# A change to a kernel

A Trainium2 kernel in raw Bass. Each change is traced through the code before it is run; then its result is given, and at the end why.

## The inputs

From the reference program:

~~~python
kernel_name = 'mk_xattn_ffn_d2_seqx_r4_99bfd0'
~~~

The reference program's inputs, by name, type and shape:

~~~text
x: float32 [8, 256, 256]
ctx_1024: float32 [8, 256, 256]
L0_xattn_in_proj_w: float32 [768, 256]
L0_xattn_in_proj_b: float32 [768]
L0_xattn_out_w: float32 [256, 256]
L0_xattn_out_b: float32 [256]
L0_ffn_router_w: float32 [16, 256]
L0_ffn_gate_up_w: float32 [16, 256, 512]
L0_ffn_down_w: float32 [16, 256, 256]
L0_ffn_shared_gate_w: float32 [512, 256]
L0_ffn_shared_up_w: float32 [512, 256]
L0_ffn_shared_down_w: float32 [256, 512]
L1_xattn_Wq: float32 [256, 256]
L1_xattn_bq: float32 [256]
L1_xattn_Wk: float32 [256, 256]
L1_xattn_bk: float32 [256]
L1_xattn_Wv: float32 [256, 256]
L1_xattn_bv: float32 [256]
L1_xattn_Wo: float32 [256, 256]
L1_xattn_bo: float32 [256]
L1_ffn_W_router: float32 [256, 8]
L1_ffn_b_router: float32 [8]
L1_ffn_W1: float32 [8, 256, 1024]
L1_ffn_b1: float32 [8, 1024]
L1_ffn_W2: float32 [8, 1024, 256]
L1_ffn_b2: float32 [8, 256]
~~~

## The kernel

This version passes the check below. Parts that the changes do not touch are left out, as marked.

~~~python
from contextlib import ExitStack
import concourse.bass as bass
from concourse import mybir
def xattn_moe_program(nc, a, out):
    F32, BF16, F16 = mybir.dt.float32, mybir.dt.bfloat16, mybir.dt.float16
    U32, I32 = mybir.dt.uint32, mybir.dt.int32
    ALU, ACT, AX = mybir.AluOpType, mybir.ActivationFunctionType, mybir.AxisListType
    ds = bass.ds
    P = 128
    N, D = a["x"].shape
    T = N // P
    KD = D // P
    TC = 4
    CW = TC * P
    NC = T // TC
# ... lines 16 to 23 left out
    SCALE = float(HD) ** -0.5
    EPS = 1e-5
    V1 = HD + 1
    KV = [1, 2]
    NE = [16, 8]
    NS = [47, 39]
    QUAD = 4
    SPREAD = [[0, 1, 3, 4, 4], [0, 2, 3, 4, 5, 7, 8]]
    GROUPS = NC
    SH = 512
    SHB = SH // P
    UPW = [512, 1024]
    HK = [2, 8]
    WCOL = [KD * UPW[l] + HK[l] * D for l in range(2)]
    PIECES = 16
    PER = [PIECES // e for e in NE]
    PCOL = [WCOL[l] // PER[l] for l in range(2)]
    WS = 64.0
    HS = [64.0, 1.0]
    PASSES = [(0, 0), (1, 0), (0, 1)]
    assert all(s * P >= 2 * N + (e - 1) * (P - 1) for s, e in zip(NS, NE))
    STEPS = lambda n: [1 << i for i in range((n - 1).bit_length())]
    ctx = ExitStack()
    with ctx:
        def sb(name, shape, dt=F32):
            return ctx.enter_context(nc.sbuf_tensor(name, shape, dt))
        def sem(name):
            return ctx.enter_context(nc.semaphore(name))
        def dram(name, shape, dt):
# ... lines 53 to 59 stand in the diff
        iota_e = consts[:, 3 * P:3 * P + 16]
        iota_c = consts[:, 3 * P + 16:3 * P + 32]
        iota_s = consts[:, 3 * P + 32:3 * P + 32 + 48]
        arena = sb("arena", [P, 38656])
        k_stack, q_stack = (arena[:, w:w + 8192].bitcast(F16).rearrange("p (h t) -> p h t", h=H // 2) for w in (0, 8192))
        k_parts, q_parts = ([arena[:, w + 1024 * u:w + 1024 * (u + 1)].bitcast(F16).rearrange("p (s m t) -> p s m t", s=PARTS, m=KD)
                             for u in range(2)] for w in (16384, 18432))
        arena2, arena3, arena4 = arena[:, 24576:28672], arena[:, 28672:33024], arena[:, 33024:38656]
        xn_all = [[arena[:, w + 1024 * c:w + 1024 * (c + 1)].rearrange("p (t d) -> p t d", t=TC) for c in range(NC)] for w in (16384, 12288)]
        EARLY = (NC - 1) * TC
        early_stats = arena[:, 20992:20992 + 6 * EARLY].rearrange("p (t n) -> p t n", n=6)
        early_mean_var = arena[:, 21088:21088 + 2 * EARLY].rearrange("p (t n) -> p t n", n=2)
        early_var, early_std, early_rstd = (arena[:, 21120 + 16 * i:21120 + 16 * i + EARLY] for i in range(3))
        wts_bytes = arena[:, :].bitcast(mybir.dt.uint8)
        wts = [arena[:, 0:PIECES * PCOL[l]].bitcast(F16).rearrange("p (q c) -> p q c", c=PCOL[l]) for l in range(2)]
        INV_AT = [16896, 8192]
        inv_col = [arena[:, w:w + 2048].bitcast(F16).rearrange("p (i b) -> p i b", b=P) for w in INV_AT]
        inv_one = [arena[:, w + 2048:w + 2048 + T * S].bitcast(F16).rearrange("p (i s) -> p i s", s=S) for w, S in zip(INV_AT, NS)]
        inv_two = [arena[:, w + 2048 + T * S:w + 2048 + 3 * T * S].bitcast(F16).rearrange("p (i v s) -> p i v s", v=2, s=S)
                   for w, S in zip(INV_AT, NS)]
        y_got = [arena[:, w:w + 2 * TC * D].rearrange("p (i t d) -> p i t d", i=2, t=TC) for w in (20480, 22528, 33024, 36608)]
        probs = [arena2[:, 1024 * i:1024 * (i + 1)] for i in range(4)]
        sh_hid = [arena2[:, 2048 * u:2048 * (u + 1)].rearrange("p (m t) -> p m t", m=SHB) for u in range(2)]
        v_all = arena3[:, 0:T * H * V1].rearrange("p (t h c) -> p t h c", t=T, h=H)
        xs = [[arena3[:, 1024 * c + 512 * part:1024 * c + 512 * (part + 1)].bitcast(F16).rearrange("p (k t) -> p k t", k=KD)
               for part in range(2)] for c in range(NC)]
        ctxT = arena2[:, 0:4096].rearrange("p (k t) -> p k t", k=KD)
        bvo = sb("bvo", [P, 2, D])
        att = sb("att", [P, D])
# ... lines 89 to 100 left out
        y_rows = [arena4[:, 4608 + 256 * u:4864 + 256 * u] for u in range(4)]
        RESULTS = [4, 2]
# ... lines 103 to 115 left out
        att_w = sb("att_w", [P, 4, KD, D])
# ... lines 117 to 123 left out
        up_home = sb("up_home", [P, 2, KD, D])
# ... lines 125 to 129 left out
        bqk_raw, bqk = sb("bqk_raw", [P, 2, KD]), sb("bqk", [P, 2, KD])
        far = arena4[0:16, 3072:3584].bitcast(F16)
        stats = sb("stats", [P, TC, 6])
        mean_var = sb("mean_var", [P, TC, 2])
        var_eps, std, rstd = (sb(n, [P, TC]) for n in ("var_eps", "std", "rstd"))
        neg_max = [sb(f"neg_max{u}", [P, H]) for u in range(2)]
        neg_maxT = sb("neg_maxT", [H, P], F16)
        att_raw = arena[:, 20480:20992]
        inv_den = sb("inv_den", [P, H, 1])
        logits = sb("logits", [P, T, 16])
        top = sb("top", [P, T, 8])
        top_i = sb("top_i", [P, T, 8], U32)
        idx_f = sb("idx_f", [P, 2, T, 1])
        scratch = [arena[:, 16896:19456], arena[:, 14336:16384]]
        hots = [[scratch[l][:, T * NE[l] * i:T * NE[l] * (i + 1)] for i in range(6)] for l in range(2)]
        over2 = [scratch[l][:, T * NE[l] * 6:(T * 6 + 16) * NE[l]].rearrange("p (e c) -> p e c", c=16) for l in range(2)]
        tiles_e, end0, end1, base = (sb(n, [P, 16]) for n in ("tiles_e", "end0", "end1", "base"))
        slot_f = sb("slot_f", [P, 2, T])
        slot = sb("slot", [P, 2, T], I32)
        le2 = [scratch[l][:, (T * 6 + 16) * NE[l]:(T * 6 + 16 + NS[l]) * NE[l]].rearrange("p (s e) -> p s e", e=NE[l]) for l in range(2)]
        exp_f = sb("exp_f", [P, 48])
        expert = sb("expert", [P, 48], I32)
        packed_f = sb("packed_f", [P, 48])
        packed = sb("packed", [P, 48], I32)
        gates = sb("gates", [P, T, 2])
        gap = sb("gap", [P, T])
        iota_b, pcol = sb("iota_b", [P, P], F16), sb("pcol", [P, 1])
        minus = sb("minus", [P, P], F16)
        inv_val = sb("inv_val", [P, 2 * T, 2], F16)
        gate_two = sb("gate_two", [P, 2 * T, 2], F16)
        tile_col = sb("tile_col", [P, 2, 2 * T], I32)
        pad = [sb(f"pad{l}", [P, 48]) for l in range(2)]
        at_f = sb("at_f", [P, 48])
        get_i, put_i = sb("get_i", [P, 48], I32), sb("put_i", [P, 48], I32)
        slot_gate = sb("slot_gate", [P, 48])
        bank = ctx.enter_context(nc.psum_tensor("bank", [P, 8, 512], F32))
        trT = bank[:, 0:2]
        kP, vP, qP = bank[:, 2:4], bank[:, 4:6], bank[:, 6:8]
        mx = [bank[:, 0], bank[:, 1]]
        sc = [bank[:, 2:4], bank[:, 4:6]]
        attP, misc = bank[:, 6], bank[:, 7]
        spare = bank[:, 4]
        rP = [bank[:, 6], bank[:, 7]]
        trR = bank[:, 4:6]
        posP, cntP = bank[:, 4], bank[:, 5]
        invP, gateP = cntP, posP
        sgP, suP = [bank[:, 0], bank[:, 1]], [bank[:, 2], bank[:, 3]]
        sdP = bank[:, 6:8]
        lowP = [bank[:, 0:2], bank[:, 2:4]]
        upP = [bank[:, 2 * u:2 * u + 2] for u in range(2)]
        yP = [bank[:, 4 + u, 0:D] for u in range(2)]
        rowsTP = [bank[:, 6 + u, 0:D] for u in range(2)]
        once = {n: sem(n) for n in ("consts_in", "ones_set", "far_set", "far_in", "w_in", "wqk_in", "wqk_ready", "gates_ready", "cnt_mm", "iota_ready", "bias_step", "sum_in")}
        x_in = [sem(f"x_in{c}") for c in range(min(NC, 2))]
        def block_sems(l):
            names = """var_ready sd_ready xn_ready bo_added k_mm v_mm tr_mm q_mm k_hi xT_ready q_hi
                kparts_ready qparts_ready v_ready chunk_step
                max_mm max_read nmt_mm nm_ready shift_in sc_mm exp_done pv_mm raw_ready ott_mm norm_step
                norm_done at_mm atT_ready op_mm x_att
                r_mm lg_ready xn_kept
                step routed
                w_hi w_lo xt_mm rows_hi rowsT_ready up_mm hid_a hidT_ready dn_mm y_ready x_ffn""".split()
            s = {n: sem(f"{n}_{l}") for n in names}
# ... lines 193 to 200 left out
            for n in ("rows_in",) + (("b1_in", "b2_in") if l else ("gathered",)):
                s[n] = [sem(f"{n}{u}_{l}") for u in range(2)]
            s["y_stored"] = [sem(f"y_stored{u}_{l}") for u in range(RESULTS[l])]
            return s
        B = [block_sems(l) for l in range(2)]
# ... lines 206 to 218 left out
        def after(eng, s, count):
            if not (isinstance(count, int) and count <= 0):
                eng.wait_ge(s, count)
# ... lines 222 to 270 left out
        def load_piece0(queue, q):
            first, e = KD * UPW[0], ORDER[0][q]
            queue.dma_start(staged[0][q][:, 0:first].rearrange("p (k n) -> p k n", k=KD),
                            a["exp_up0"][e].rearrange("(k p) n -> p k n", p=P)).then_inc(B[0]["w_staged"][q % 3], 16)
            queue.dma_start(staged[0][q][:, first:WCOL[0]].rearrange("p (k n) -> p k n", k=HK[0]),
                            a["exp_dn0"][e].rearrange("(k p) n -> p k n", p=P)).then_inc(B[0]["w_staged"][q % 3], 16)
        W_IN, WQK_IN = 5 * 16, 3 * 16
        def load_attention_weights(queue, l):
            s = B[l]
            w = a[f"att_w{l}"].rearrange("(q p) n -> p q n", p=P)
            queue.dma_start(att_w[:, 0:2].rearrange("p w k n -> p (w k) n"), w[:, 0:2 * KD]).then_inc(once["wqk_in"], 16)
            for g in range(2):
                queue.dma_start(bqk_raw[64 * g:64 * g + 64].rearrange("p b m -> p (b m)"),
                                a[f"bqk{l}"][64 * g:64 * g + 64].rearrange("(s r) c -> r s c", s=4)).then_inc(once["wqk_in"], 16)
            queue.dma_start(att_w[:, 2:4].rearrange("p w k n -> p (w k) n"), w[:, 2 * KD:4 * KD]).then_inc(once["w_in"], 16)
            for i in range(2):
                queue.dma_start(bvo[:, i], a[f"bvo{l}"][i:i + 1, :].to_broadcast([P, D])).then_inc(once["w_in"], 16)
            queue.dma_start(router_w[:, :, 0:NE[l]],
                            a[f"router_w{l}"].rearrange("(k p) e -> p k e", p=P)).then_inc(once["w_in"], 16)
            queue.dma_start(router_b[:, 0:NE[l]], a[f"router_b{l}"].to_broadcast([P, NE[l]])).then_inc(once["w_in"], 16)
        COUNTED, INVERTED = [2, 4], [3, 5]
        GATED = 6
        by_token = lambda x, c: x.rearrange("(t p) d -> p t d", p=P)[:, c * TC:(c + 1) * TC]
        block = ctx.enter_context(nc.Block())
        @block.sync
        def _(sp):
            def project(l):
                s = B[l]
                sp.wait_ge(once["far_set"], l + 1)
# ... lines 300 to 306 stand in the diff
                else:
                    for c in range(NC - 1):
                        keys(0, c)
                        queries(0, c)
                        if c == 0:
                            for raw, name in ((sh_gate, "sh_gate"), (sh_up, "sh_up")):
                                sp.dma_start(raw, a[name].rearrange("(k p) n -> p k n", p=P)).then_inc(sh["w_in"], 16)
            def keys(l, c):
                s = B[l]
                sp.wait_ge(s["kparts_ready"], c + 1)
                stack(sp, k_stack, k_parts[c % 2], c, 1, s["k_in"][c % 2])
            def queries(l, c):
                s = B[l]
                sp.wait_ge(s["qparts_ready"], c + 1)
                stack(sp, q_stack, q_parts[c % 2], c, 0, s["q_in"][c % 2])
            def attend(l):
                s = B[l]
                if l == 0:
                    for i in range(T):
                        place_shift(sp, 0, i)
                        if i == 1:
                            keys(0, NC - 1)
                        if i == 2:
                            queries(0, NC - 1)
                        if i == 5:
                            sp.wait_ge(s["q_mm"], NC)
                            sp.wait_ge(sh["w_in"], 2 * 16)
                            sp.dma_start(sh_down, a["sh_down"].rearrange("(k p) n -> p k n", p=P)).then_inc(sh["w_in"], 16)
                        if 6 <= i < 9:
# ... lines 336 to 362 left out
                s = B[1]
                if STAGE1[q] == "p8":
                    stacked(sp, s["k_in"], NC - 1)
                    stacked(sp, s["q_in"], NC - 1)
                if STAGE1[q] in ("p14", "p15"):
                    sp.wait_ge(s["pv_mm"], 2 * T)
                if STAGE1[q] == "t":
                    sp.wait_ge(s["r_mm"], NC)
                if STAGE1[q] == "w":
                    sp.wait_ge(s["op_mm"], T)
                if STAGE1[q] in STAGE1[:q]:
                    low_done(sp, max(e for e in range(q) if STAGE1[e] == STAGE1[q]))
                if LANDED1[q] != "ahead" and LANDED1[q] in LANDED1[:q]:
                    sp.wait_ge(s["w_staged"][LANDED1[q]], 16 * LANDED1[:q].count(LANDED1[q]))
                r = ORDER[1][q]
                w, k = (a["exp_up1"], KD) if r % 2 == 0 else (a["exp_dn1"], HK[1])
                sp.dma_start(staged[1][q].rearrange("p (k n) -> p k n", k=k),
                             w[r // 2].rearrange("(k p) n -> p k n", p=P)).then_inc(s["w_staged"][LANDED1[q]], 16)
            def load_biases():
                s, S = B[1], NS[1]
                sp.wait_ge(s["routed"], 3)
                def step(i, u):
                    e = sp.value_load(expert[0:1, ds(i, 1)], min_val=0, max_val=NE[1] - 1)
                    after(sp, s["hid_a"], (i - 1) * 2)
                    sp.dma_start(b1_col[u], a["exp_b1"][ds(e, 1)].rearrange("o p k -> p (o k)")).then_inc(s["b1_in"][u], 16)
                    after(sp, s["y_ready"], i - 1)
                    sp.dma_start(b2_row[u], a["exp_b2"][ds(e, 1)].to_broadcast([P, D])).then_inc(s["b2_in"][u], 16)
                in_all_pairs(sp, S, step)
            def load_context(l, lo, hi):
# ... lines 392 to 402 stand in the diff
            load_context(0, 0, 1)
            load_x(0)
            sp.dma_start(consts[:], a["consts"]).then_inc(once["consts_in"], 16)
            load_context(0, 1, NC)
            for c in range(1, NC):
                load_x(c)
            for l in range(2):
                project(l)
                attend(l)
                if l == 0:
                    load_weights0()
                    sp.wait_ge(sh["gu_mm"], NC * SHB * 2)
# ... lines 415 to 421 stand in the diff
                    load_biases()
            for u in range(2):
                sp.wait_ge(B[1]["y_stored"][u], (NS[1] + 1 - u) // 2 * 16)
        @block.tensor
        def _(pe):
            mm, tr = nc.tensor.matmul, nc.tensor.transpose
            def keep_running(to, n, cols):
                for _ in range(n):
                    mm(to[:, 0:cols], ident, consts[:, 0:cols], start=True, stop=True)
            def project(l):
                s = B[l]
                wq, wk = wqk[l][:, 0], wqk[l][:, 1]
                pe.wait_ge(once["wqk_ready"], (l + 1) * 2)
                def keys(c):
                    if l:
                        pe.wait_ge(s["ctx_in"][0], NC * 16)
                    else:
                        pe.wait_ge(s["ctx_in"][min(c, 1)], 16 if c == 0 else (NC - 1) * 16)
                    after(pe, s["kparts_ready"], c)
                    for m in range(KD):
                        for k in range(KD):
                            last = mm(kP[:, m], wk[:, k, m * P:(m + 1) * P], ctxT[:, k, c * CW:(c + 1) * CW], start=k == 0, stop=k == KD - 1)
                    last.then_inc(s["k_mm"], 1)
                def turn_tokens(c, u):
                    if l == 0 and c == NC - 1:
                        pe.wait_ge(s["xT_ready"], c)
                        keep_running(trT[:, 0], 3, 3 * P)
                    pe.wait_ge(s["xn_ready"], c + 1)
                    after(pe, s["xT_ready"], c)
# ... lines 451 to 454 left out
                def values(c):
                    after(pe, s["v_ready"], c)
                    for t in range(TC):
                        for k in range(KD):
                            last = mm(vP[:, t // 2, (t % 2) * D:(t % 2 + 1) * D], ctxT[:, k, c * CW + t * P:c * CW + (t + 1) * P], wv[:, k],
# ... lines 460 to 470 left out
                def output_bias():
# ... lines 472 to 476 left out
                    for k in range(KD):
                        last = mm(bank[:, 6, 0:D], att[:, k * P:(k + 1) * P], wo[:, k], start=k == 0, stop=k == KD - 1)
                    last.then_inc(once["bias_step"], 1)
                if l == 0:
# ... lines 481 to 484 left out
                    pe.wait_ge(once["iota_ready"], 2)
# ... lines 486 to 500 left out
                else:
                    keys(0)
                    output_bias()
                    pe.wait_ge(B[0]["y_ready"], NS[0])
# ... lines 505 to 546 left out
            def attend(l):
# ... lines 548 to 611 left out
                def project_out(i):
                    pe.wait_ge(s["atT_ready"], i + 1)
                    for k in range(KD):
                        last = mm(misc[:, 0:D], attT[:, k], wo[:, k], start=k == 0, stop=k == KD - 1)
# ... lines 616 to 696 left out
            def invert(l):
                s, S = B[l], NS[l]
# ... lines 699 to 728 left out
            def shared_down(c, u):
# ... lines 730 to 734 left out
                for t in range(TC):
                    for k in range(SHB):
                        last = mm(sdP[:, t // 2, (t % 2) * D:(t % 2 + 1) * D], sh_hid[u][:, k, t * P:(t + 1) * P], sh_down[:, k],
                                  start=k == 0, stop=k == SHB - 1)
                last.then_inc(sh["d_mm"], 1)
            def experts(l):
                s, S = B[l], NS[l]
# ... lines 742 to 762 left out
                def find_second(e, k):
                    for part in range(2):
                        pe.lower_ap(wts_bytes[:, ds(e + place_of(1, part, k * D), 2 * D)].bitcast(F16))
# ... lines 766 to 802 left out
                def may_finish(i):
                    after(pe, s["y_ready"], i - 1)
                    pe.wait_ge(s["hidT_ready"], (i + 1) * (4 if l else 2))
                def second_product(e, u, n):
                    k, (w, x) = n // len(PASSES), PASSES[n % len(PASSES)]
                    last = mm(yP[u], hidT[u][x][:, k], weights(e, 1, w, k * D, D), start=n == 0, stop=n == n_second - 1)
                    if n == n_second - 1:
                        last.then_inc(s["dn_mm"], 1)
# ... lines 811 to 879 left out
        def _(act):
# ... lines 881 to 887 left out
            def project(l):
# ... lines 889 to 916 left out
                def output_bias():
                    act.wait_ge(once["bias_step"], l * 5 + 1)
                    fn(att[:], bank[:, 7, 0:D], ACT.Copy).then_inc(once["bias_step"], 1)
# ... lines 920 to 961 left out
            def attend(l):
# ... lines 963 to 987 left out
                def copy_attention(i):
                    act.wait_ge(s["at_mm"], i + 1)
                    after(act, s["op_mm"], i)
                    fn(attT[:].rearrange("p k t -> p (k t)"), misc[:, 0:D], ACT.Copy).then_inc(s["atT_ready"], 1)
# ... lines 992 to 1093 left out
            def experts0():
                s, S = B[0], NS[0]
# ... lines 1096 to 1102 left out
                def gate(i, u):
                    act.wait_ge(s["up_mm"], 2 * i + 1)
                    after(act, s["hid_v"], i - 1)
                    fn(gate_act[u], upP[u][:, 0, 0:D], ACT.Silu, scale=1 / WS).then_inc(s["hid_a"], 1)
# ... lines 1107 to 1110 left out
            def experts1():
                s, S = B[1], NS[1]
# ... lines 1113 to 1140 left out
        def _(dve):
# ... lines 1142 to 1144 left out
            def normalise(l, c, u, chain, n, free):
# ... lines 1146 to 1151 left out
                v.tensor_scalar(var_eps[:], mean_var[:, :, 1], EPS, None, ALU.add).then_inc(B[l]["var_ready"], 1)
# ... lines 1153 to 1155 left out
                for t in range(TC):
                    last = v.tensor_scalar(xn[u][:, t], x_res[:, ds(c * TC + t, 1)].rearrange("p o d -> p (o d)"),
                                           mean_var[:, t, 0:1], rstd[:, t:t + 1], ALU.subtract, ALU.mult)
                last.then_inc(B[l]["xn_ready"], 1)
            def project(l):
                s = B[l]
                def cut_rest(parts, f, bias, s_ready):
                    for m in range(KD):
                        last = v.scalar_tensor_tensor(out=parts[:, 1, m], in0=f[:, m], scalar=bias[:, m:m + 1], in1=parts[:, 0, m],
                                                      op0=ALU.add, op1=ALU.subtract)
# ... lines 1166 to 1182 left out
                def output_bias():
                    dve.wait_ge(once["bias_step"], l * 5 + 3)
                    v.tensor_tensor(bvo[:, 1], bank[:, 6, 0:D], bvo[:, 1], ALU.add).then_inc(once["bias_step"], 1)
# ... lines 1186 to 1224 left out
            def keep_first(l):
                dve.wait_ge(B[l]["nmt_mm"], 1)
                v.tensor_scalar(neg_maxT[:], mx[0][0:H, 0:P], 1 / SHIFT, None, ALU.mult).then_inc(B[l]["nm_ready"], 1)
            def attend(l):
# ... lines 1229 to 1238 left out
                def keep_maxima(i):
                    dve.wait_ge(s["nmt_mm"], i + 1)
                    after(dve, s["shift_in"], i * 2 * 16)
                    v.tensor_scalar(neg_maxT[:], misc[0:H, 0:P], 1 / SHIFT, None, ALU.mult).then_inc(s["nm_ready"], 1)
                def divide(i):
# ... lines 1244 to 1248 left out
                    v.tensor_tensor(att[:].rearrange("p (h d) -> p h d", h=H), sums[:, :, 0:HD],
                                    inv_den[:].to_broadcast([P, H, HD]), ALU.mult).then_inc(s["norm_done"], 1)
                def add(i):
                    dve.wait_ge(s["op_mm"], i + 1)
                    x = x_res[:, ds(i, 1)].rearrange("p o d -> p (o d)")
                    v.tensor_tensor(x, misc[:, 0:D], x, ALU.add).then_inc(s["x_att"], 1)
                chain = routing[l]
                def step(i, u):
# ... lines 1257 to 1267 left out
                    if not first:
                        add(i - 1)
# ... lines 1270 to 1279 left out
                    if left == 1:
# ... lines 1281 to 1285 left out
                        v.tensor_scalar(early_var, early_mean_var[:, :, 1], EPS, None, ALU.add).then_inc(s["var_ready"], 1)
# ... lines 1287 to 1299 left out
                def apply(c, of, r):
                    for t in range(TC):
                        last = v.tensor_scalar(xn_all[l][c][:, t], x_res[:, c * TC + t], of[:, t, 0:1], r[:, t:t + 1], ALU.subtract, ALU.mult)
# ... lines 1303 to 1305 left out
                add(T - 1)
# ... lines 1307 to 1313 left out
                v.tensor_scalar(var_eps[:], mean_var[:, :, 1], EPS, None, ALU.add).then_inc(s["var_ready"], 1)
# ... lines 1315 to 1317 left out
            def route(l):
                s, E = B[l], NE[l]
                chain = routing[l]
                def step(c, u):
# ... lines 1322 to 1329 left out
                    v.tensor_tensor(logits[:, ds(c * TC, TC), 0:E], rP[u][:, 0:TC * E].rearrange("p (t e) -> p t e", t=TC),
                                    router_b[:, 0:E].rearrange("p (o e) -> p o e", o=1).to_broadcast([P, TC, E]),
                                    ALU.add).then_inc(s["lg_ready"], 1)
# ... lines 1333 to 1340 left out
            def dispatch(l):
                s, E, S = B[l], NE[l], NS[l]
# ... lines 1343 to 1358 left out
                v.tensor_tensor(h1, over_t(iota_e[:, 0:E]), idx_f[:, 0].to_broadcast([P, T, E]), ALU.is_equal)
                chain.then(v.tensor_tensor(h2, over_t(iota_e[:, 0:E]), idx_f[:, 1].to_broadcast([P, T, E]), ALU.is_equal))
                v.tensor_tensor(ha, h1, h2, ALU.add).then_inc(s["routed"], 1)
# ... lines 1362 to 1370 left out
                for d in STEPS(T):
                    v.tensor_copy(dst[:, 0:d], src[:, 0:d])
                    chain.then(v.tensor_tensor(dst[:, d:T], src[:, d:T], src[:, 0:T - d], ALU.add))
# ... lines 1374 to 1379 left out
                chain.then(v.reduce_sum(tiles_e[:, 0:E], over[:, 0:E], axis=AX.X))
                src, dst = tiles_e, end0
                for d in STEPS(E):
                    v.tensor_copy(dst[:, 0:d], src[:, 0:d])
                    chain.then(v.tensor_tensor(dst[:, d:E], src[:, d:E], src[:, 0:E - d], ALU.add))
# ... lines 1385 to 1388 left out
                chain.then(v.tensor_tensor(le[:, 0:S, 0:E], end[:, 0:E].rearrange("p (o e) -> p o e", o=1).to_broadcast([P, S, E]),
                                           iota_s[:, 0:S].rearrange("p (s o) -> p s o", o=1).to_broadcast([P, S, E]), ALU.is_le))
                chain.then(v.reduce_sum(exp_f[:, 0:S], le[:, 0:S, 0:E], axis=AX.X))
                chain.then(v.tensor_scalar(exp_f[:, 0:S], exp_f[:, 0:S], float(E - 1), None, ALU.min))
                v.tensor_copy(expert[:, 0:S], exp_f[:, 0:S])
                chain.then(v.tensor_copy(packed_f[:, 0:S], exp_f[:, 0:S]))
                for k in range(1, QUAD + 2):
                    chain.then(v.scalar_tensor_tensor(out=packed_f[:, 0:S - k], in0=exp_f[:, k:S], scalar=float(E ** k),
                                                      in1=packed_f[:, 0:S - k], op0=ALU.mult, op1=ALU.add))
# ... lines 1398 to 1405 left out
                chain.then(v.tensor_scalar(base[:, 0:E], base[:, 0:E], float(P), None, ALU.mult))
                chain.then(v.tensor_tensor(other, run, cn, ALU.subtract))
                chain.then(v.tensor_tensor(other, other, over_t(base[:, 0:E]), ALU.add))
                chain.then(v.tensor_tensor(other, posP[:, 0:T * E].rearrange("p (t e) -> p t e", t=T), other, ALU.add))
                for i, h in enumerate((h1, h2)):
                    chain.then(v.tensor_tensor(cn, h, other, ALU.mult))
                    chain.then(v.reduce_sum(slot_f[:, i], cn, axis=AX.X))
                v.tensor_copy(slot[:], slot_f[:]).then_inc(s["routed"], 1)
                if l == 1:
# ... lines 1415 to 1418 left out
                    chain.then(v.tensor_scalar(slot_f[:, 0], gap[:], 1.0, None, ALU.add))
                    chain.then(v.reciprocal(gates[:, :, 0], slot_f[:, 0]))
                    chain.then(v.tensor_tensor(gates[:, :, 1], gates[:, :, 0], gap[:], ALU.mult))
# ... lines 1422 to 1428 left out
                    v.reduce_sum(slot_gate[:, 0:S], gateP[:, 0:2 * S].rearrange("p (v s) -> p s v", v=2), axis=AX.X).then_inc(s["routed"], 1)
            def inverse_values(l, values):
                n, S = 2 * T, NS[l]
                return v.tensor_tensor(inv_two[l], inv_one[l].rearrange("p i (o s) -> p i o s", o=1).to_broadcast([P, n, 2, S]),
                                       values[:].rearrange("p i (v o) -> p i v o", o=1).to_broadcast([P, n, 2, S]), ALU.mult)
            def inverse(l):
                s, chain, n, S = B[l], own[l], 2 * T, NS[l]
                dve.wait_ge(s["routed"], 3)
                flat = slot[:].rearrange("p i t -> p (i t)")
                v.tensor_scalar(tile_col[:, 0], flat, 7, None, ALU.logical_shift_right)
                chain.then(v.tensor_scalar(tile_col[:, 1], flat, P - 1, None, ALU.bitwise_and))
                of_slot = lambda k, m, lo=0, hi=n: tile_col[:, k, lo:hi].rearrange("p (i o) -> p i o", o=1).to_broadcast([P, hi - lo, m])
                def columns(lo, hi):
                    v.tensor_tensor(inv_col[l][:, lo:hi], iota_b[:].rearrange("p (o b) -> p o b", o=1).to_broadcast([P, hi - lo, P]),
                                    of_slot(1, P, lo, hi), ALU.is_equal)
                if l == 0:
                    shared_hidden(2, 0)
                    cut_low(0, 8)
                    cut_low(0, 9)
                    shared_add(1)
                    columns(0, n // 2)
                    shared_hidden(2, 1)
                    columns(n // 2, n)
                    shared_hidden(2, 2)
                    cut_low(0, 10)
                    shared_hidden(2, 3)
                else:
                    columns(0, n)
                chain.then(v.tensor_tensor(inv_one[l], iota_b[:, 0:S].rearrange("p (o s) -> p o s", o=1).to_broadcast([P, n, S]), of_slot(0, S), ALU.is_equal))
                if l == 0:
                    shared_hidden(3, 0)
                inverse_values(l, inv_val).then_inc(s["routed"], 1)
            def inverse_read(l):
                s, chain, S = B[l], own[l], NS[l]
                dve.wait_ge(once["cnt_mm"], INVERTED[l])
                p_of, tile_of = invP[:, 0:S], invP[:, S:2 * S]
                v.tensor_scalar(pad[0][:, 0:S], tile_of, 0.0, pcol[:], ALU.is_equal, ALU.mult)
                if l:
                    v.tensor_scalar(pad[1][:, 0:S], tile_of, 0.0, float(N), ALU.is_equal, ALU.mult)
                chain.then(v.tensor_scalar(at_f[:, 0:S], tile_of, float(P), None, ALU.mult))
                chain.then(v.tensor_tensor(at_f[:, 0:S], at_f[:, 0:S], p_of, ALU.add))
                chain.then(v.tensor_tensor(put_i[:, 0:S], at_f[:, 0:S], pad[0][:, 0:S], ALU.add))
                last = v.tensor_scalar(get_i[:, 0:S], put_i[:, 0:S], N - 1, None, ALU.bitwise_and)
                if l:
                    chain.then(last)
                    last = v.tensor_tensor(put_i[:, 0:S], get_i[:, 0:S], pad[1][:, 0:S], ALU.add)
                last.then_inc(s["routed"], 1)
            def shared_low(w):
                dve.wait_ge(sh["p_hi"], w + 1)
                v.scalar_tensor_tensor(out=sh_parts[w][1], in0=(sh_gate, sh_up)[w], scalar=WS, in1=sh_parts[w][0],
                                       op0=ALU.mult, op1=ALU.subtract).then_inc(sh["p_lo"], 1)
            def tokens_low(c):
                dve.wait_ge(sh["p_hi"], 3 + c)
                v.tensor_tensor(xs[c][1], xnf[c % 2], xs[c][0], ALU.subtract).then_inc(sh["p_lo"], 1)
            def shared_hidden(c, m):
                dve.wait_ge(sh["gu_mm"], (c * SHB + m) * 2 + 2)
                dve.wait_ge(sh["act"], c * SHB + m + 1)
                if m == 0:
                    after(dve, sh["d_mm"], c - 1)
                v.tensor_tensor(sh_hid[c % 2][:, m], suP[m % 2], sh_act[:, (m % 2) * 512:(m % 2 + 1) * 512], ALU.mult).then_inc(sh["hid"], 1)
            def shared_add(c):
                dve.wait_ge(sh["d_mm"], c + 1)
                x = x_res[:, ds(c * TC, TC)].rearrange("p (b t) d -> p b (t d)", b=2)
                v.scalar_tensor_tensor(out=x, in0=sdP, scalar=1 / WS, in1=x, op0=ALU.mult, op1=ALU.add).then_inc(sh["x"], 1)
            def cut_low(l, q):
                s = B[l]
                dve.wait_ge(s["w_hi"], q + 1)
                high, low = (wts[l][:, ds(ORDER[l][q] * 2 + part, 1)].rearrange("p o c -> p (o c)") for part in range(2))
                v.scalar_tensor_tensor(out=low, in0=staged[l][q], scalar=WS, in1=high, op0=ALU.mult, op1=ALU.subtract).then_inc(s["w_lo"], 1)
# ... lines 1498 to 1507 left out
            def keep_result(l, i, w):
                s, u, n = B[l], w % 2, RESULTS[l]
                dve.wait_ge(s["dn_mm"], i + 1)
                after(dve, s["y_stored"][w % n], (i // n) * 16)
                if l == 0:
                    v.tensor_scalar(y_rows[w], yP[u], 1 / (WS * HS[0]), None, ALU.mult).then_inc(s["y_ready"], 1)
                else:
                    dve.wait_ge(s["b2_in"][u], (i // 2 + 1) * 16)
                    v.scalar_tensor_tensor(out=y_rows[u], in0=yP[u], scalar=1 / (WS * HS[1]), in1=b2_row[u],
                                           op0=ALU.mult, op1=ALU.add).then_inc(s["y_step"], 1)
                    dve.wait_ge(s["y_step"], i + 1)
                    v.tensor_scalar(y_rows[u], y_rows[u], slot_gate[:, ds(i, 1)], None, ALU.mult).then_inc(s["y_ready"], 1)
            def experts(l):
                s, S = B[l], NS[l]
                def hidden0(i, u):
# ... lines 1523 to 1525 left out
                    v.scalar_tensor_tensor(out=hid[:, 0:D], in0=upP[u][:, 1, 0:D], scalar=HS[0] / WS, in1=gate_act[u],
                                           op0=ALU.mult, op1=ALU.mult).then_inc(s["hid_v"], 1)
                    dve.wait_ge(s["hid_v"], i + 1)
                    after(dve, s["dn_mm"], i - 1)
                    hidden_parts(0, hid[:, 0:D], [hidT[u][part][:, 0:KD].rearrange("p k t -> p (k t)") for part in range(2)], i)
                def hidden1(i, u):
                    after(dve, s["dn_mm"], i - 1)
                    for half in range(2):
                        dve.wait_ge(s["hid_a"], 2 * i + half + 1)
                        hidden_parts(1, hid[:, half * 512:(half + 1) * 512],
                                     [hidT[u][part][:, half * 4:half * 4 + 4].rearrange("p k t -> p (k t)") for part in range(2)],
                                     2 * i + half)
                hidden = hidden1 if l else hidden0
                def step(i, w):
                    u = w % 2
                    if not (isinstance(i, int) and i + 2 >= S):
                        row_parts(l, i + 2, u)
                    if not (isinstance(i, int) and i < 1):
                        keep_result(l, i - 1, (w - 1) % 4)
                    if not (isinstance(i, int) and i + 1 >= S):
                        hidden(i + 1, 1 - u)
                if l == 0:
                    row_parts(0, 0, 0)
                    row_parts(0, 1, 1)
                hidden(0, 0)
                if l:
                    in_all_pairs(dve, S, step)
                else:
                    in_all_quads(dve, S, step)
                keep_result(l, S - 1, (S - 1) % 4)
            def combine(l, g):
# ... lines 1557 to 1563 stand in the diff
                                                      in1=x_res[:, t], op0=ALU.mult, op1=ALU.add)
                        if i == 1:
                            last.then_inc(s["x_ffn"], 1)
                    if i == 0:
                        chain.then(last)
                dve.wait_ge(s["x_ffn"], (g + 1) * T // GROUPS)
            dve.wait_ge(once["consts_in"], 16)
            v.tensor_scalar(minus[:], ident, -1 / WS, None, ALU.mult)
            dve.wait_ge(once["cnt_mm"], 1)
            v.tensor_copy(iota_b[:], bank[:, 6, 0:P]).then_inc(once["iota_ready"], 1)
            v.tensor_copy(pcol[:], bank[:, 7, 0:1]).then_inc(once["iota_ready"], 1)
            dve.wait_ge(once["iota_ready"], 2)
            v.tensor_copy(inv_val[:, :, 0], pcol[:].to_broadcast([P, 2 * T])).then_inc(once["iota_ready"], 1)
            v.tensor_copy(inv_val[:, :, 1], iota_b[:, TOKENS // P:TOKENS // P + 2 * T]).then_inc(once["iota_ready"], 1)
            dve.wait_ge(once["iota_ready"], 4)
            for l in range(2):
                project(l)
                attend(l)
                route(l)
                dispatch(l)
                if l == 0:
                    inverse(0)
                    cut_low(0, 11)
                    shared_add(2)
                    cut_low(0, 12)
                    inverse_read(0)
                    shared_hidden(3, 1)
                    cut_low(0, 13)
                    shared_hidden(3, 2)
                    cut_low(0, 14)
                    shared_hidden(3, 3)
                    cut_low(0, 15)
                    shared_add(3)
                else:
                    cut_low(1, 13)
                    cut_low(1, 14)
                    row_parts(1, 0, 0)
                    row_parts(1, 1, 1)
                    cut_low(1, 15)
# ... lines 1603 to 1625 stand in the diff
                    pool.wait_ge(s["xn_ready"], c + 1)
                    x = x_res[:, ds(c * TC, TC)]
                    pool.tensor_tensor(x, x, bvo[:, 1:2].to_broadcast([P, TC, D]), ALU.add).then_inc(s["bo_added"], 1)
                in_pairs(pool, NC, add_bias)
                def keep_sum(c):
                    pool.wait_ge(s["x_att"], (c + 1) * TC)
                    pool.dma_start(by_token(out, c), x_res[:, c * TC:(c + 1) * TC]).then_inc(once["sum_in"], 16)
                if l:
                    for c in range(NC - 1):
                        keep_sum(c)
                for c in range(NC):
                    pool.wait_ge(s["xn_ready"], NC + c + 1)
                    pool.dma_start(by_token(xn_d[l], c), xn_all[l][c]).then_inc(s["xn_kept"], 16)
                if l:
                    keep_sum(NC - 1)
                S = NS[l]
                pool.wait_ge(s["xn_kept"], NC * 16)
                pool.wait_ge(s["routed"], 5)
                if l:
                    pool.wait_ge(once["sum_in"], NC * 16)
                if l == 0:
                    pool.wait_ge(s["w_lo"], 14)
                def get(i):
                    after(pool, s["xt_mm"], i - 1)
                    pool.indirect_dma_start(rows[l][i % 2], None, xn_d[l],
# ... lines 1651 to 1670 stand in the diff
    import concourse.bacc as bacc
    from concourse import mybir as mb
    from concourse.bass_utils import run_bass_kernel_spmd as run
    g = {k: np.asarray(v) for k, v in inputs.items()}
    shape = g["x"].shape
    d = shape[-1]
    p = 128
    c = np.zeros((p, 3 * p + 32 + 48), np.float32)
    c[:, 0:p] = np.eye(p)
    c[:, p:2 * p] = np.arange(p)[:, None] < np.arange(p)[None, :]
    c[:, 2 * p:3 * p] = 1
    c[:, 3 * p:3 * p + 16] = np.arange(16)
    c[:, 3 * p + 16:3 * p + 32] = p * np.arange(16)
    c[:, 3 * p + 32:] = np.arange(48)
    cols = lambda b: b.reshape(2, p).T
    w0, b0 = g["L0_xattn_in_proj_w"], g["L0_xattn_in_proj_b"]
    arrays = {
        "ones_row": np.full((1, 16384), 0x3F803F80, np.uint32).view(np.float32),
        "x": g["x"].reshape(-1, d), "ctxT": g["ctx_1024"].reshape(-1, d).T, "consts": c,
        "att_w0": np.concatenate([w0[0:d].T, w0[d:2 * d].T, w0[2 * d:].T, g["L0_xattn_out_w"].T]),
        "att_w1": np.concatenate([g[f"L1_xattn_W{n}"].T for n in "qkvo"]),
        "bqk0": np.concatenate([cols(b0[0:d]), cols(b0[d:2 * d])], 1),
        "bqk1": np.concatenate([cols(g["L1_xattn_bq"]), cols(g["L1_xattn_bk"])], 1),
        "bvo0": np.stack([b0[2 * d:], g["L0_xattn_out_b"]]), "bvo1": np.stack([g["L1_xattn_bv"], g["L1_xattn_bo"]]),
        "router_w0": g["L0_ffn_router_w"].T, "router_w1": g["L1_ffn_W_router"],
        "router_b0": np.zeros((1, 16), np.float32), "router_b1": g["L1_ffn_b_router"][None],
        "sh_gate": g["L0_ffn_shared_gate_w"].T, "sh_up": g["L0_ffn_shared_up_w"].T, "sh_down": g["L0_ffn_shared_down_w"].T,
        "exp_up0": g["L0_ffn_gate_up_w"], "exp_dn0": g["L0_ffn_down_w"],
        "exp_up1": g["L1_ffn_W1"], "exp_dn1": g["L1_ffn_W2"],
# ... lines 1700 to 1708 left out
~~~

## The check

Each version is built for the chip and then run in the instruction-level simulator with its race detector on. The run must end, and the outputs must be finite and agree with the reference within bounds. A version can fail by a data race, a semaphore race, a deadlock, NaN or inf, wrong values, a read of memory that it has not written, or a refusal by the build. The simulator fills memory that was never written with NaN and refuses most reads of bytes that still belong to an earlier tile.

## Change 1, to the kernel above

~~~diff
--- before.py
+++ after.py
@@ -53,7 +53,7 @@
             return nc.dram_tensor(name, shape, dt, kind="Internal").ap()
         TOKENS = 48 * P
         xn_d = [dram(f"xn_d{l}", (N, D), F32) for l in range(2)]
-        y_d = dram("y_d", (NS[0] * P, D), F32)
+        y_d = dram("y_d", (TOKENS + 2 * N, D), F32)
         x_res = sb("x_res", [P, T, D])
         consts = sb("consts", list(a["consts"].shape))
         ident, ltri, ones = consts[:, 0:P], consts[:, P:2 * P], consts[:, 2 * P:3 * P]
@@ -300,7 +300,13 @@
                 for g in range(2):
                     sp.dma_start(k_stack[64 * g + KR:64 * g + KR + 1].rearrange("o h t -> o (h t)"), far).then_inc(once["far_in"], 16)
                 if l:
+                    for u in range(RESULTS[0]):
+                        sp.wait_ge(B[0]["y_stored"][u], (NS[0] + RESULTS[0] - 1 - u) // RESULTS[0] * 16)
+                    load_results(0)
+                    load_results(1)
                     keys(1, 0)
+                    load_results(2)
+                    load_results(3)
                     keys(1, 1)
                     queries(1, 0)
                     queries(1, 1)
@@ -392,11 +398,11 @@
                 for c in range(lo, hi):
                     sp.dma_start(ctxT[:, :, ds(c * CW, CW)],
                                  a["ctxT"].rearrange("(k p) t -> p k t", p=P)[:, :, ds(c * CW, CW)]).then_inc(B[l]["ctx_in"][0 if l else min(c, 1)], 16)
-            def store_results():
+            def load_results(c):
                 s = B[0]
-                for i in range(NS[0]):
-                    sp.wait_ge(s["y_ready"], i + 1)
-                    sp.dma_start(y_d[i * P:(i + 1) * P], y_rows[i % 4]).then_inc(s["y_stored"][i % 4], 16)
+                after(sp, s["gathered"][c % 2], c // 2 * 2 * 16)
+                for i in range(2):
+                    sp.dma_start(y_got[c][:, i], by_token(y_d[TOKENS + i * N:TOKENS + (i + 1) * N], c)).then_inc(s["gathered"][c % 2], 16)
             def load_x(c):
                 of_chunk = slice(c * TC, (c + 1) * TC)
                 sp.dma_start(x_res[:, of_chunk], a["x"].rearrange("(t p) d -> p t d", p=P)[:, of_chunk]).then_inc(x_in[min(c, 1)], 16)
@@ -415,7 +421,6 @@
                     load_attention_weights(sp, 1)
                     sp.wait_ge(sh["d_mm"], NC)
                     load_context(1, 0, NC)
-                    store_results()
                 else:
                     for q in (7, 6, 8, 9, 10, 11, 12, 13, 14, 15):
                         load_weights1(q)
@@ -1557,7 +1562,7 @@
                 s = B[l]
                 chain = own[l]
                 dve.wait_ge(once["gates_ready"], l + 1)
-                dve.wait_ge(s["gathered"][g % 2], (g // 2 + 1) * 2 * TC * 16)
+                dve.wait_ge(s["gathered"][g % 2], (g // 2 + 1) * 2 * 16)
                 for i in range(2):
                     for t in range(g * T // GROUPS, (g + 1) * T // GROUPS):
                         last = v.scalar_tensor_tensor(out=x_res[:, t], in0=y_got[g][:, i, t - g * TC], scalar=gates[:, t, i:i + 1],
@@ -1603,23 +1608,11 @@
                 experts(l)
         @block.gpsimd
         def _(pool):
-            def gather_results():
-                s = B[0]
-                for u in range(RESULTS[0]):
-                    pool.wait_ge(s["y_stored"][u], (NS[0] + RESULTS[0] - 1 - u) // RESULTS[0] * 16)
-                for c in range(NC):
-                    after(pool, s["gathered"][c % 2], c // 2 * 2 * TC * 16)
-                    for i in range(2):
-                        for t in range(TC):
-                            pool.indirect_dma_start(y_got[c][:, i, t], None, y_d, bass.IndirectOffsetOnAxis(
-                                ap=slot[:, i, c * TC + t:c * TC + t + 1], axis=0)).then_inc(s["gathered"][c % 2], 16)
             pool.memset(far, SHIFT).then_inc(once["far_set"], 1)
             for l in range(2):
                 s = B[l]
                 if l == 0:
                     pool.memset(v_all[:, :, :, HD:V1].rearrange("p t h o -> p (t h) o"), 1.0).then_inc(once["ones_set"], 1)
-                if l:
-                    gather_results()
                 pool.wait_ge(once["bias_step"], l * 5 + 4)
                 pool.wait_ge(s["qparts_ready"], NC)
                 def add_bias(c, u):
@@ -1651,20 +1644,23 @@
                                             bass.IndirectOffsetOnAxis(ap=get_i[:, i:i + 1], axis=0)).then_inc(s["rows_in"][i % 2], 16)
                 def put(i):
                     pool.wait_ge(s["y_ready"], i + 1)
+                    if l == 0:
+                        pool.indirect_dma_start(y_d, bass.IndirectOffsetOnAxis(ap=put_i[:, i:i + 1], axis=0),
+                                                y_rows[i % 4], None).then_inc(s["y_stored"][i % 4], 16)
+                        return
                     after(pool, s["y_stored"][1 - i % 2], (i + 1) // 2 * 16)
                     pool.indirect_dma_start(out, bass.IndirectOffsetOnAxis(ap=put_i[:, i:i + 1], axis=0),
                                             y_rows[i % 2], None, bounds_check=N - 1, oob_is_err=False, compute_op=ALU.add).then_inc(s["y_stored"][i % 2], 16)
                 BEHIND = 5
-                for i in range(S + BEHIND if l else S):
+                for i in range(S + BEHIND):
                     if i < S:
                         get(i)
-                    if l and i >= BEHIND:
+                    if i >= BEHIND:
                         put(i - BEHIND)
                     if l == 0 and i == BEHIND:
                         pool.wait_ge(sh["hid"], NC * SHB)
                         pool.memset(v_all[:, :, :, HD:V1].rearrange("p t h o -> p (t h) o"), 1.0).then_inc(once["ones_set"], 1)
                 if l == 0:
-                    pool.wait_ge(s["dn_mm"], S)
                     pool.memset(far, SHIFT).then_inc(once["far_set"], 1)
 def kernel(**inputs):
     import numpy as np
~~~

### Trace

1. The hunks in order.
   - `y_d` grows from 47·128 = 6016 rows to `TOKENS + 2 * N` rows.
   - SP `project(1)` waits on all four `y_stored` semaphores, then calls `load_results(0..3)` around `keys(1, 0)`.
   - `store_results` (SP, plain stores) is replaced by `load_results(c)`: two plain loads into `y_got[c]`, counted on `gathered[c % 2]`.
   - The `store_results()` call is removed.
   - `combine` waits for `(g // 2 + 1) * 2 * 16`.
   - `gather_results` is removed from Pool.
   - `put(i)` gains a layer 0 branch: an indirect scatter of `y_rows[i % 4]` into `y_d` at `put_i[:, i]`, counted on `y_stored[i % 4]`.
   - The get/put loop runs to S + 5 in both layers, and `wait_ge(dn_mm, S)` before `memset(far)` is dropped.

2. Sizes. `y_got` lists four chunks and `att_w` etc. fit D = 256. With NC = 4 and TC = 4, T = 16 and N = 2048. The assert agrees: 47·128 = 6016 ≥ 4096 + 15·127 = 6001. TOKENS = 6144, so `y_d` has 10240 rows.

3. Are the scatter indices right? `inv_val[:, :, 0]` is `pcol`, and `inv_val[:, :, 1]` is iota 48..79. For a used slot with column i·16 + t, `at_f` = (48 + 16i + t)·128 + p = 6144 + 2048i + token. The maximum is 10239, in bounds. `load_results` reads rows `TOKENS + i*N` onward through `by_token`, giving [128, 4, 256], the shape of `y_got[c][:, i]`. Every (choice, token) has one slot, so all 4096 rows read have been written. `get_i` masks with 2047, and 6144 is a multiple of 2048. The values match.

4. Where do empty slots go? For them `tile_of` = 0 and `p_of` = 0, so `pad[0]` = `pcol` and `put_i` = p. Every empty slot at partition p, in any tile, is scattered to row p of `y_d`. There are 6016 − 4096 = 1920 empty slots over 47 tiles but only 128 dump rows, so on average 15 writes share each row. Nothing reads rows 0..127, so values are safe; the order of the writes is a separate question.

5. Are two such writes ordered? The layer 0 branch has one wait, `pool.wait_ge(s["y_ready"], i + 1)`, then issues and returns. It returns before `after(pool, s["y_stored"][1 - i % 2], ...)`, which is what orders neighbouring puts in layer 1.
   - put(0): waits `y_ready` ≥ 1 and writes `y_rows[0]`.
   - put(1): waits `y_ready` ≥ 2. `keep_result(0, 1, 1)` waits `dn_mm` ≥ 2 and no `y_stored` (count 0). Nothing waits for put(0) to land.
   - put(20): its `keep_result` waits `y_stored[0]` ≥ 80, that is put(16). Puts 18 and 19 may be in flight.
   - put(46), the last: `keep_result` waits `y_stored[2]` ≥ 176, that is put(42). Puts 43, 44 and 45 are unordered with it.
   So puts four apart are ordered, and puts one or two apart are not. The get side does not order those: `get(i)` waits for `xt_mm`, which shows no get later than `get(i - 2)` landed, and that one was issued ahead of both.

6. Does one queue order them? The Trainium skill's DMA page says that two DMAs through the same engine and queue are not ordered in their writes, and that only the completion semaphore orders them. Both being issued by Pool does not close this.

7. Must near tiles share a pad partition? The slots hold each expert's tokens from partition 0 up, so a partly filled tile leaves its high partitions empty. 1920 empty slots over 128 rows cannot be kept one per row. If for every row the writing tiles were at least four apart, there would be at most 12 writers per row and 1536 writes in all; 1920 exceeds that. Some pair of puts less than four apart therefore writes the same row, whatever the routing. A detector that takes the whole `y_d` as the footprint would find the pair too.

8. Semaphore counts. `y_stored` for u = 0..3 waits 50//4 = 12, 12, 12, 11 times 16, and puts give 12, 12, 12, 11. `gathered[0]`: chunk 0 brings it to 32, chunk 2 is issued after the wait for 32 and brings it to 64; `combine(0)` and `combine(2)` wait for 32 and 64. Exact.

9. Does dropping `dn_mm` expose `far`? put(46) waits `y_ready` ≥ 47, and `keep_result(0, 46, 2)` waited for `dn_mm` ≥ 47 before that. The dropped wait is implied.

10. Is `y_got` free when SP writes it? Chunks 0 and 1 lie at words 20480..24575, inside `wts[0]` (16·1536 = 24576 words). Chunk 3 covers 36608..38655, including `y_rows` at 37632..38655. The complete `y_stored` counts imply that all second products and all reads of `y_rows` are done. `far` at 36096..36607 touches neither chunk 2 (33024..35071) nor chunk 3.

11. Deadlock? At Pool trip i, put(i−5) needs `y_ready` i−4, whose `keep_result` needs put(i−9), already issued. At i = 5 the wait on `sh["hid"]` rests on `shared_hidden(3, 3)`, which precedes `experts(0)` on Vector. SP's `keys(1, 0)` before chunk 2's load depends on Vector lines left out, so that order is not judged. `far_set` 2 comes after the last put, which waits for nothing from SP in layer 1.

12. Is `put_i` overwritten too early? Layer 1's `inverse_read` follows `combine`, which follows `gathered`, hence all `y_stored`.

13. Weighing. Addresses, counts and buffer reuse hold. The one open place is step 5: scatters to dump rows 0..127 of `y_d`, up to four in flight, with a row shared by puts less than four apart (step 7). It cannot alter a value, so it can fail only through the race detector, and whether that follows indirect DRAM rows is the remaining doubt. The forecast is a data race between neighbouring layer 0 puts.

Verdict before the run: it fails with a data race (chance of passing: 45 in 100).

### Result

The version failed with a data race.

~~~text
RaceCondition: Single-core race (core 0)
WRITE(y_d) without proper synchronization with prior op WRITE(y_d) that updates y_stored0_0 to 32, but this WRITE only waited on y_stored0_0 >= 16. Both are SDMA packets (numbered per (queue, engine) ring, over the whole run, in the order their producers registered them): prior is packet #18 on SWDGE queue 0 (qPoolDynamic) engine 4; current is packet #22 on SWDGE queue 0 (qPoolDynamic) engine 4: same ring (engine 4), but no packet from #18 up to (not including) #22 carries DMB or WB, and a bit on the later packet itself orders nothing before it. Remedy: DMB or WB on the earlier packet (or one  [cut]
Prior Instruction I-11694 :  PL DMACopy out=[dt.float32@y_d_set:[[256, 10240], [1, 256]]] in=[dt.float32@arena_set+37632:[[38656, 128], [1, 256]], dt.int32@put_i_set+4:[[48, 128], [1, 1]], R[Pool_last_index_11692]] queue=qPoolDynamic mode=Copy oob_is_err=True cce_op=AluOpType.bypass single_packet=False ant_dge_precooked=False  update:S[y_stored0_0]+=16
Current Instruction I-11710 :  PL DMACopy out=[dt.float32@y_d_set:[[256, 10240], [1, 256]]] in=[dt.float32@arena_set+38144:[[38656, 128], [1, 256]], dt.int32@put_i_set+6:[[48, 128], [1, 1]], R[Pool_last_index_11708]] queue=qPoolDynamic mode=Copy oob_is_err=True cce_op=AluOpType.bypass single_packet=False ant_dge_precooked=False  update:S[y_stored2_0]+=16
~~~

## Trying a fix

Step 5 found this fault, with steps 4 and 7. The message pairs put(4) (`put_i` column 4, `y_stored0_0` to 32) with put(6) (column 6, `y_stored2_0`). put(6) had only `y_stored0_0` ≥ 16, which is put(0). A repair must wait for each preceding scatter; its text is cut.

~~~diff
--- before.py
+++ after.py
@@ -1646,4 +1646,5 @@
                     pool.wait_ge(s["y_ready"], i + 1)
                     if l == 0:
+                        after(pool, s["y_stored"][(i - 1) % 4], (i + 3) // 4 * 16)
                         pool.indirect_dma_start(y_d, bass.IndirectOffsetOnAxis(ap=put_i[:, i:i + 1], axis=0),
                                                 y_rows[i % 4], None).then_inc(s["y_stored"][i % 4], 16)
~~~

Puts 0 to i-1 give semaphore `(i - 1) % 4` exactly `(i + 3) // 4` increments of 16, so put(i) starts after put(i-1) has landed, and by induction after every earlier one. put(0) skips the wait. put(4) now precedes put(6). The wait needs only a scatter already issued, so it brings no deadlock. The remaining risk is a second fault, hidden so far, in the plain loads or in layer 1. Chance of passing: 86 in 100.

The patched version passed the check.

The run confirms that a landed predecessor before each layer 0 put removes the race; the patched version was not run on a chip. "A repair must wait for each preceding scatter" is too strong: a dump row of its own for each empty slot, set at the `pad[0]` line, would also remove the shared rows. The wait cures the fault but orders puts that share no row as well, and gives up the overlap of up to four scatters.

## Why change 1 failed

The deciding rule stands in the message and on the Trainium skill's DMA page: one ring does not order two writes; here that takes the completion semaphore (the message also accepts DMB or WB). Before the change the shared `pad[0]` value was harmless, because layer 0 stored each tile to its own `y_d[i * P:(i + 1) * P]`.

The code reads `y_d` only from `TOKENS` on, so the clash in rows 0..127 would not alter a chip's results. Only the checker objects.

The trace in hindsight. The forecast was right, and by the real cause. Steps 4 and 5 decide the case and hold: shared dump rows, and no order between near puts. The reported pair is two apart, within step 5's window.

Step 13's doubt is settled: the detector follows indirect DRAM writes. Its first report is not put(0) with put(1), which were just as unordered, so it likely compares the rows really written. The patched version orders all layer 0 puts and so does not test that.

Step 12 rested on left-out lines for where `combine` is called; step 11 left the order behind `keys(1, 0)` open.

To carry over. When plain stores become indirect scatters, work out the row that padding or empty slots get in each DMA, and check that scatters which can be in flight together share no row, even one that nothing reads.
